# A change to a kernel

A Trainium2 kernel in raw Bass. Each change is traced through the code before it is run; then its result is given, and at the end why.

## The inputs

The reference program's inputs, by name, type and shape:

~~~text
L0_attn_input_embeddings: float32 [8, 256, 128]
L0_attn_token_ids: int32 [2, 256]
L0_attn_w_qkv: float32 [384, 128]
L0_attn_b_qkv: float32 [384]
L0_attn_w_out: float32 [128, 128]
L0_attn_b_out: float32 [128]
L0_ffn_fc1_A: float32 [32, 128, 64]
L0_ffn_fc1_B: float32 [32, 64, 512]
L0_ffn_fc2_A: float32 [32, 512, 64]
L0_ffn_fc2_B: float32 [32, 64, 128]
L0_ffn_fc1_logits: float32 [32]
L0_ffn_fc2_logits: float32 [32]
~~~

## The kernel

This version passes the check below.

~~~python
from contextlib import ExitStack
import concourse.bass as bass
from concourse import mybir
F32 = mybir.dt.float32
F32R = mybir.dt.float32r
BF16 = mybir.dt.bfloat16
ALU = mybir.AluOpType
ACT = mybir.ActivationFunctionType
AX = mybir.AxisListType
P = 128
B, S, D = 8, 256, 128
H, HD = 16, 8
WIN = 16
HALO = WIN // 2
QB = 32
KW = QB + WIN
NQ = 4
BLOCKS = S // QB
NWIN = BLOCKS + 1
XW = NWIN * QB
TILES = S // P
F = 512
FI = F // P
NP, R = 32, 64
CH = NP * R // P
PAIR = 2
PAIRS = 2 * CH // PAIR
WARM = 6
KK = P // R
LAST = ((0, 1), (2,), (3,))
GT = 4
GROUPS = B * TILES // GT
EPS = 1e-5
SCALE = float(HD) ** -0.5
FIRST_CHUNKS = 3
C_BQKV, C_QM, C_LG, C_END = 0, 3, 7, 7 + 2 * NP
W_V, W_BAND, W_PICK, W_END = 0, D, D + 3 * KW, 2 * D + 3 * KW
def block_kernel(nc, x, xt, w_qk_t, small, v_masks, late, weights, out):
    x_v = x.rearrange("b (t p) d -> p (b t) d", p=P)
    out_v = out.rearrange("b (t p) d -> p (b t) d", p=P)
    weights_v = weights.rearrange("(c p) f -> p c f", p=P)
    with ExitStack() as ctx:
        def sb(name, shape, dt=F32):
            return ctx.enter_context(nc.sbuf_tensor(name, shape, dt))
        def sem(name):
            return ctx.enter_context(nc.semaphore(name))
        small_sb = sb("small_sb", [P, C_END])
        bqkv = small_sb[:, C_BQKV:C_QM]
        qm = small_sb[:, C_QM:C_LG]
        lg = small_sb[:, C_LG:C_END].rearrange("p (n k) -> p n k", n=2)
        v_masks_sb = sb("v_masks_sb", [P, W_END])
        wvT = v_masks_sb[:, W_V:W_BAND].rearrange("p (u e) -> p u e", u=NQ)
        band_f = v_masks_sb[:, W_BAND:W_PICK].rearrange("p (n k) -> p n k", n=3)
        pick_f = v_masks_sb[:, W_PICK:W_END]
        late_sb = sb("late_sb", [P, 3 * P])
        woutT = late_sb[:, 0:D]
        ident = late_sb[:, D:2 * D]
        bout = late_sb[:, 2 * D:3 * D]
        wqkT = sb("wqkT", [P, 2, D])
        pick_bf = sb("pick_bf", [P, P], BF16)
        band_bf = sb("band_bf", [P, BLOCKS, KW], BF16)
        bqm = sb("bqm", [P, NQ])
        row_bias = sb("row_bias", [P, D])
        xT = sb("xT", [P, B, XW])
        qx = sb("qx", [P, BLOCKS, NQ, QB])
        kx = sb("kx", [P, S + WIN])
        vx = sb("vx", [P, 2, NWIN, NQ, NQ, HD + 1])
        top = sb("top", [P, NQ, BLOCKS])
        pr = sb("pr", [P, NQ, BLOCKS, 2 * QB])
        pT = sb("pT", [P, 2, NQ, BLOCKS, 2, QB])
        rden = sb("rden", [P, BLOCKS * NQ])
        cx = sb("cx", [P, BLOCKS, NQ * HD])
        cT = sb("cT", [P, BLOCKS, QB])
        z = sb("z", [P, TILES, D])
        stats = sb("stats", [P, TILES, 6])
        mv = sb("mv", [P, TILES, 2])
        rstd = sb("rstd", [P, TILES])
        xr = sb("xr", [P, B * TILES, D])
        x1 = sb("x1", [P, B * TILES, D])
        x1h = sb("x1h", [P, B * S], F32R)
        x1l = sb("x1l", [P, B * S], F32R)
        lmax = sb("lmax", [P, 2])
        lsh = sb("lsh", [P, 2, NP])
        lexp = sb("lexp", [P, 2, NP])
        lsum = sb("lsum", [P, 2])
        linv = sb("linv", [P, 2])
        wcol = sb("wcol", [P, 2 * CH])
        parts = sb("parts", [P, 2 * CH, D + F])
        w1h = sb("w1h", [P, F], F32R)
        w1l = sb("w1l", [P, F], F32R)
        w2t = sb("w2t", [P, F])
        w2 = sb("w2", [P, FI, D])
        hT = sb("hT", [P, FI, GT * P])
        zz = sb("zz", [P, GT, D])
        stats2 = sb("stats2", [P, GT, 6])
        mv2 = sb("mv2", [P, GT, 2])
        veps2 = sb("veps2", [P, GT])
        rstd2 = sb("rstd2", [P, GT])
        yo = sb("yo", [P, 2, GT, D])
        warm = sb("warm", [P, 1])
        warm_in = sb("warm_in", [P, 512], BF16)
        epsc = sb("epsc", [P, GT])
        halfc = sb("halfc", [P, GT])
        ps = ctx.enter_context(nc.psum_tensor("ps", [P, 8, 512], F32))
        s_ps = ps[:, 0:NQ, 0:BLOCKS * KW]
        v_ps = ps[:, 5, 0:NWIN * NQ * HD]
        y_ps = ps[:, 5, 0:S]
        xt_ps = ps[:, 4, 0:S]
        cx_ps = ps[:, 6, 0:BLOCKS * NQ * (HD + 1)]
        w_ps = ps[:, 7, :]
        w2_ps = ps[:, 7, :]
        h_ps = [ps[:, i, :] for i in range(FI)]
        ff_ps = ps[:, 6, :]
        fl_ps = [ps[:, 4 + t, 0:D] for t in range(GT)]
        def q_ps(b):
            return ps[:, 6, 0:S] if b == 1 else ps[:, 4, 0:S]
        def k_ps(b):
            return ps[:, 7, 0:S] if b == 0 else ps[:, 6, S:2 * S] if b == 1 else ps[:, 4, S:2 * S]
        wqk_loaded = sem("wqk_loaded")
        small_loaded = sem("small_loaded")
        v_masks_loaded = sem("v_masks_loaded")
        late_loaded = sem("late_loaded")
        xT_loaded = [sem(f"xT_loaded{b}") for b in range(B)]
        xr_loaded = [sem(f"xr_loaded{b}") for b in range(B)]
        chunk_loaded = [sem(f"chunk_loaded{n}") for n in range(PAIR)]
        stored = [sem(f"stored{n}") for n in range(2)]
        warm_made = sem("warm_made")
        warmed = sem("warmed")
        xT_cleared = sem("xT_cleared")
        kx_cleared = sem("kx_cleared")
        pr_cleared = sem("pr_cleared")
        vx_cleared = sem("vx_cleared")
        vx_ones = sem("vx_ones")
        consts_made = sem("consts_made")
        masks_made = sem("masks_made")
        bqm_made = sem("bqm_made")
        rowb_ready = sem("rowb_ready")
        rowb_made = sem("rowb_made")
        lg_step = sem("lg_step")
        lg_exp = sem("lg_exp")
        wcol_made = sem("wcol_made")
        nar_scaled = sem("nar_scaled")
        x_biased = sem("x_biased")
        qk_ready = sem("qk_ready")
        qk_placed = sem("qk_placed")
        v_ready = sem("v_ready")
        v_placed = sem("v_placed")
        scored = sem("scored")
        max_found = sem("max_found")
        shifted = sem("shifted")
        exp_done = sem("exp_done")
        p_turned = sem("p_turned")
        attended = sem("attended")
        den_inverted = sem("den_inverted")
        normalised = sem("normalised")
        cx_turned = sem("cx_turned")
        y_ready = sem("y_ready")
        z_added = sem("z_added")
        stats_made = sem("stats_made")
        mv_made = sem("mv_made")
        var_eps = sem("var_eps")
        rstd_made = sem("rstd_made")
        x1_centred = sem("x1_centred")
        x1_made = sem("x1_made")
        x1_turned = sem("x1_turned")
        x1T_copied = sem("x1T_copied")
        x1T_split = sem("x1T_split")
        composed = sem("composed")
        w1_copied = sem("w1_copied")
        w1_split = sem("w1_split")
        w2t_copied = sem("w2t_copied")
        w2_ready = sem("w2_ready")
        w2_copied = sem("w2_copied")
        h_ready = sem("h_ready")
        h_done = sem("h_done")
        ff_ready = sem("ff_ready")
        tile_ready = sem("tile_ready")
        zz_made = sem("zz_made")
        stats2_made = sem("stats2_made")
        mv2_made = sem("mv2_made")
        var2_eps = sem("var2_eps")
        rstd2_made = sem("rstd2_made")
        yo_made = sem("yo_made")
        block = ctx.enter_context(nc.Block())
        @block.sync
        def _(sp):
            sp.dma_start(wqkT[:, :, :], w_qk_t.rearrange("d (n m) -> d n m", n=2)).then_inc(wqk_loaded, 16)
            sp.dma_start(v_masks_sb[:, :], v_masks).then_inc(v_masks_loaded, 16)
            def load_xT(b):
                sp.dma_start(xT[:, b, HALO:HALO + S], xt[:, b, :]).then_inc(xT_loaded[b], 16)
            def load_xr(b):
                ts = slice(b * TILES, (b + 1) * TILES)
                sp.dma_start(xr[:, ts, :], x_v[:, ts, :]).then_inc(xr_loaded[b], 16)
            def load_chunk(c):
                if c >= PAIR:
                    sp.wait_ge(chunk_loaded[c % PAIR], 16 * (c // PAIR))
                sp.dma_start(parts[:, c, :], weights_v[:, c, :]).then_inc(chunk_loaded[c % PAIR], 16)
            load_xT(1)
            load_chunk(0)
            load_chunk(1)
            load_xT(2)
            load_xr(0)
            for c in range(2, 2 * CH):
                load_chunk(c)
                if c % 4 == 0 and c // 4 + 2 < B:
                    load_xT(c // 4 + 2)
                if c % 4 == 2 and c // 4 + 1 < B:
                    load_xr(c // 4 + 1)
            for g in range(GROUPS - 1):
                sp.wait_ge(yo_made, GT * (g + 1))
                sp.dma_start(out_v[:, g * GT:(g + 1) * GT, :], yo[:, g % 2, :, :]).then_inc(stored[g % 2], 16)
            g = GROUPS - 1
            for tiles in LAST:
                a, e = tiles[0], tiles[-1] + 1
                sp.wait_ge(yo_made, GT * g + e)
                sp.dma_start(out_v[:, g * GT + a:g * GT + e, :], yo[:, g % 2, a:e, :]).then_inc(stored[g % 2], 16)
            sp.wait_ge(stored[0], 16 * GROUPS // 2)
            sp.wait_ge(stored[1], 16 * (GROUPS // 2 - 1 + len(LAST)))
        @block.tensor
        def _(pe):
            done_chunks = [0]
            def project(b):
                if b == 0:
                    pe.wait_ge(wqk_loaded, 16)
                elif b >= 2:
                    pe.wait_ge(qk_placed, (NQ + 1) * (b if b > 2 else 1))
                pe.wait_ge(xT_loaded[b], 16)
                if b >= 5:
                    pe.wait_ge(x1T_split, b - 4)
                xb = xT[:, b, HALO:HALO + S]
                pe.matmul(q_ps(b), wqkT[:, 0, :], xb, start=True, stop=True).then_inc(qk_ready, 1)
                pe.matmul(k_ps(b), wqkT[:, 1, :], xb, start=True, stop=True).then_inc(qk_ready, 1)
            def values(b):
                if b == 0:
                    pe.wait_ge(v_masks_loaded, 16)
                    pe.wait_ge(xT_cleared, 2)
                if b >= 1:
                    pe.wait_ge(v_placed, NQ * b)
                if b >= 2:
                    pe.wait_ge(z_added, b - 1)
                for m in range(NWIN):
                    for u in range(NQ):
                        mm = pe.matmul(v_ps[QB * u:QB * (u + 1), m * NQ * HD:(m + 1) * NQ * HD],
                                       xT[:, b, m * QB:(m + 1) * QB], wvT[:, u, :], start=True, stop=True)
                mm.then_inc(v_ready, 1)
            def scores(b):
                if b == 0:
                    pe.wait_ge(masks_made, 4)
                    pe.wait_ge(kx_cleared, 1)
                else:
                    pe.wait_ge(shifted, 2 * b)
                pe.wait_ge(qk_placed, (NQ + 1) * (b + 1))
                for j in range(NQ):
                    r = slice(QB * j, QB * (j + 1))
                    pe.matmul(s_ps[:, j, :], pick_bf[r, :], band_bf[r, :, :], start=True, stop=False,
                              skip_group_check=True)
                for m in range(BLOCKS):
                    for j in range(NQ):
                        r = slice(QB * j, QB * (j + 1))
                        mm = pe.matmul(s_ps[:, j, m * KW:(m + 1) * KW], qx[r, m, :, :], kx[r, m * QB:m * QB + KW],
                                       start=False, stop=(m == BLOCKS - 1), skip_group_check=True)
                        if m == BLOCKS - 1 and j % 2 == 1:
                            mm.then_inc(scored, 1)
            def attend(b, half):
                if half == 0:
                    pe.wait_ge(p_turned, 2 * (b + 1))
                    pe.wait_ge(v_placed, NQ * (b + 1))
                    if b == 0:
                        pe.wait_ge(vx_ones, 2 * NQ)
                    else:
                        pe.wait_ge(normalised, b)
                for m in range(half * BLOCKS // 2, (half + 1) * BLOCKS // 2):
                    for j in range(NQ):
                        o = cx_ps[QB * j:QB * (j + 1), m * NQ * (HD + 1):(m + 1) * NQ * (HD + 1)]
                        for w in range(2):
                            mm = pe.matmul(o, pT[:, b % 2, j, m, w, :], vx[:, b % 2, m + w, j, :, :],
                                           start=(w == 0), stop=(w == 1))
                if half == 1:
                    mm.then_inc(attended, 1)
            def project_out(b):
                if b > 0:
                    pe.wait_ge(z_added, b)
                pe.wait_ge(v_placed, NQ * min(b + 2, B))
                pe.wait_ge(cx_turned, b + 1)
                for t in range(TILES):
                    mm = pe.matmul(y_ps[:, t * D:(t + 1) * D], cT[:, t * GT:(t + 1) * GT, :],
                                   woutT[:, :], start=True, stop=True)
                mm.then_inc(y_ready, 1)
            def turn_x1(b):
                if b > 0:
                    pe.wait_ge(x1T_split, b)
                pe.wait_ge(qk_placed, (NQ + 1) * min(b + 5, B))
                pe.wait_ge(x1_made, b + 1)
                for t in range(TILES):
                    mm = pe.transpose(xt_ps[:, t * P:(t + 1) * P], x1[:, b * TILES + t, :], ident[:, :])
                mm.then_inc(x1_turned, 1)
            def compose(count):
                for c in range(done_chunks[0], done_chunks[0] + count):
                    if c % PAIR == 0:
                        pe.wait_ge(nar_scaled, c // PAIR + 1)
                    if c == CH:
                        pe.wait_ge(w1_split, 1)
                    mm = pe.matmul(w_ps, parts[:, c, 0:D], parts[:, c, D:], start=(c % CH == 0), stop=(c % CH == CH - 1),
                                   skip_group_check=True)
                    if c % CH == CH - 1:
                        mm.then_inc(composed, 1)
                done_chunks[0] += count
            def ff_in(g, i):
                f = slice(i * P, (i + 1) * P)
                tokens = slice(g * GT * P, (g + 1) * GT * P)
                pe.wait_ge(x1T_split, 2 * (g + 1))
                if g > 0:
                    pe.wait_ge(h_done, FI * (g - 1) + i + 1)
                pe.matmul(h_ps[i], w1h[:, f], x1h[:, tokens], start=True, stop=False)
                pe.matmul(h_ps[i], w1h[:, f], x1l[:, tokens], start=False, stop=False)
                pe.matmul(h_ps[i], w1l[:, f], x1h[:, tokens], start=False, stop=True).then_inc(h_ready, 1)
            def ff_out(g, i):
                pe.wait_ge(h_done, FI * g + i + 1)
                for t in range(GT):
                    mm = pe.matmul(ff_ps[:, t * D:(t + 1) * D], hT[:, i, t * P:(t + 1) * P], w2[:, i, :],
                                   start=(i == 0 and t == 0), stop=(i == FI - 1), skip_group_check=True)
                return mm
            def ff_tile(g, t, i):
                pe.wait_ge(h_done, FI * g + i + 1)
                return pe.matmul(fl_ps[t], hT[:, i, t * P:(t + 1) * P], w2[:, i, :],
                                 start=(i == 0), stop=(i == FI - 1))
            pe.wait_ge(warm_made, 1)
            for n in range(WARM):
                pe.matmul(ps[:, 0, :], warm_in[:, 0:P], warm_in[:, :], start=True, stop=True)
            project(0)
            values(0)
            project(1)
            scores(0)
            compose(FIRST_CHUNKS)
            project(2)
            pe.wait_ge(late_loaded, 16)
            pe.wait_ge(qk_placed, 2 * (NQ + 1))
            pe.matmul(ps[:, 6, 0:D], bqkv[:, 2:3].broadcast_to([P, P]), woutT[:, :],
                      start=True, stop=True).then_inc(rowb_ready, 1)
            for b in range(B - 1):
                scores(b + 1)
                if b >= 1:
                    project_out(b - 1)
                else:
                    compose(1)
                    pe.wait_ge(rowb_made, 1)
                compose(1)
                attend(b, 0)
                compose(1)
                if b >= 2:
                    turn_x1(b - 2)
                attend(b, 1)
                compose(1)
                values(b + 1)
                compose(1)
                if b + 3 < B:
                    project(b + 3)
            b = B - 1
            pe.wait_ge(shifted, 2 * B)
            ff_in(0, 0)
            ff_in(0, 1)
            project_out(b - 1)
            attend(b, 0)
            attend(b, 1)
            turn_x1(b - 2)
            pe.wait_ge(w2t_copied, 1)
            for i in range(FI):
                mm = pe.transpose(w2_ps[:, i * D:(i + 1) * D], w2t[:, i * P:(i + 1) * P], ident[:, :])
            mm.then_inc(w2_ready, 1)
            ff_in(0, 2)
            ff_in(0, 3)
            project_out(b)
            pe.wait_ge(w2_copied, 1)
            pe.wait_ge(normalised, B)
            for i in range(FI):
                mm = ff_out(0, i)
            mm.then_inc(ff_ready, 1)
            turn_x1(B - 2)
            for g in range(1, GROUPS - 1):
                ff_in(g, 0)
                ff_in(g, 1)
                ff_in(g, 2)
                pe.wait_ge(zz_made, g)
                ff_out(g, 0)
                if g == 1:
                    turn_x1(B - 1)
                ff_in(g, 3)
                ff_out(g, 1)
                ff_out(g, 2)
                ff_out(g, 3).then_inc(ff_ready, 1)
            g = GROUPS - 1
            for i in range(FI):
                ff_in(g, i)
            pe.wait_ge(zz_made, g)
            for t in range(GT):
                ff_tile(g, t, 0)
            for t in range(GT):
                ff_tile(g, t, 1)
                ff_tile(g, t, 2)
                ff_tile(g, t, 3).then_inc(tile_ready, 1)
        @block.scalar
        def _(act):
            act.dma_start(xT[:, 0, HALO:HALO + S], xt[:, 0, :]).then_inc(xT_loaded[0], 16)
            act.dma_start(small_sb[:, :], small).then_inc(small_loaded, 16)
            act.dma_start(late_sb[:, :], late).then_inc(late_loaded, 16)
            act.wait_ge(warm_made, 1)
            act.activation(warm[:, :], warm_in[:, 0:1], ACT.Exp).then_inc(warmed, 1)
            def place_q(b):
                act.wait_ge(qk_ready, 2 * b + 1)
                if b > 0:
                    act.wait_ge(scored, 2 * b)
                for u in range(NQ):
                    act.activation(qx[:, :, u, :], q_ps(b).rearrange("p (m q) -> p m q", q=QB), ACT.Identity,
                                   bias=bqm[:, u:u + 1],
                                   scale=qm[:, u:u + 1]).then_inc(qk_placed, 1)
            def place_k(b):
                act.wait_ge(qk_ready, 2 * (b + 1))
                act.activation(kx[:, HALO:HALO + S], k_ps(b), ACT.Identity,
                               bias=bqkv[:, 1:2]).then_inc(qk_placed, 1)
            def place_v(b):
                act.wait_ge(v_ready, b + 1)
                for u in range(NQ):
                    r = slice(QB * u, QB * (u + 1))
                    act.activation(vx[r, b % 2, :, :, u, 0:HD],
                                   v_ps[r, :].rearrange("p (m j d) -> p m j d", m=NWIN, j=NQ),
                                   ACT.Copy).then_inc(v_placed, 1)
            def exponentials(b, n):
                act.wait_ge(shifted, 2 * b + n + 1)
                p = pr[:, 2 * n:2 * n + 2, :, 0:KW].rearrange("p c m k -> p (c m) k")
                act.activation(p, p, ACT.Exp).then_inc(exp_done, 1)
            def copy_x1T(b):
                act.wait_ge(x1_turned, b + 1)
                act.activation(x1h[:, b * S:(b + 1) * S], xt_ps, ACT.Copy).then_inc(x1T_copied, 1)
            def gelu(g, i):
                act.wait_ge(h_ready, FI * g + i + 1)
                if g > 0:
                    act.wait_ge(ff_ready, g)
                act.activation(hT[:, i, :], h_ps[i], ACT.Gelu_apprx_tanh).then_inc(h_done, 1)
            act.wait_ge(bqm_made, 1)
            place_q(0)
            act.wait_ge(lg_step, 2)
            act.activation(lexp[:, :, :], lsh[:, :, :], ACT.Exp).then_inc(lg_exp, 1)
            act.wait_ge(vx_cleared, 2)
            place_v(0)
            act.wait_ge(kx_cleared, 1)
            for b in range(-1, B - 1):
                if b == 3:
                    act.wait_ge(composed, 1)
                    act.activation(w1h[:, :], w_ps, ACT.Copy).then_inc(w1_copied, 1)
                if b + 2 < B:
                    place_q(b + 2)
                exponentials(b + 1, 0)
                if b + 2 < B:
                    place_k(b + 2)
                if b >= 2:
                    copy_x1T(b - 2)
                exponentials(b + 1, 1)
                if b >= 0:
                    place_v(b + 1)
            act.wait_ge(composed, 2)
            act.activation(w2t[:, :], w_ps, ACT.Copy).then_inc(w2t_copied, 1)
            gelu(0, 0)
            gelu(0, 1)
            copy_x1T(B - 3)
            act.wait_ge(w2_ready, 1)
            act.activation(w2[:, :, :].rearrange("p i d -> p (i d)"), w2_ps, ACT.Copy).then_inc(w2_copied, 1)
            gelu(0, 2)
            gelu(0, 3)
            copy_x1T(B - 2)
            for g in range(1, GROUPS):
                gelu(g, 0)
                if g == 1:
                    copy_x1T(B - 1)
                for i in range(1, FI):
                    gelu(g, i)
        @block.vector
        def _(dve):
            dve.memset(warm_in[:, :], 0.0).then_inc(warm_made, 1)
            dve.memset(xT[:, :, 0:HALO], 0.0).then_inc(xT_cleared, 1)
            dve.memset(xT[:, :, HALO + S:], 0.0).then_inc(xT_cleared, 1)
            dve.memset(kx[:, :], 0.0).then_inc(kx_cleared, 1)
            dve.memset(pr[:, :, :, KW:].rearrange("p c m k -> p (c m) k"), 0.0).then_inc(pr_cleared, 1)
            dve.wait_ge(small_loaded, 16)
            dve.tensor_scalar(bqm[:, :], qm, bqkv[:, 0:1], None, ALU.mult).then_inc(bqm_made, 1)
            dve.tensor_reduce(lmax[:, :], lg, AX.X, ALU.max).then_inc(lg_step, 1)
            dve.wait_ge(lg_step, 1)
            dve.tensor_tensor(lsh[:, :, :], lg, lmax[:, :].unsqueeze(2).broadcast_to([P, 2, NP]),
                              ALU.subtract).then_inc(lg_step, 1)
            dve.wait_ge(qk_ready, 2)
            dve.wait_ge(kx_cleared, 1)
            dve.tensor_scalar(kx[:, HALO:HALO + S], k_ps(0), bqkv[:, 1:2], None, ALU.add).then_inc(qk_placed, 1)
            dve.wait_ge(lg_exp, 1)
            dve.tensor_reduce(lsum[:, :], lexp[:, :, :], AX.X, ALU.add).then_inc(lg_step, 1)
            dve.wait_ge(lg_step, 3)
            dve.reciprocal(linv[:, :], lsum[:, :]).then_inc(lg_step, 1)
            dve.wait_ge(lg_step, 4)
            dve.tensor_tensor(wcol[:, :].rearrange("p (n c) -> p n c", n=2), lexp[:, :, 0:CH],
                              linv[:, :].unsqueeze(2).broadcast_to([P, 2, CH]), ALU.mult).then_inc(wcol_made, 1)
            dve.wait_ge(vx_cleared, 2)
            for n in range(2):
                for u in range(NQ):
                    dve.memset(vx[QB * u:QB * (u + 1), n, :, :, u, HD], 1.0).then_inc(vx_ones, 1)
            dve.wait_ge(pr_cleared, 1)
            def shift(b, n):
                s4 = s_ps[:, 2 * n:2 * n + 2, :].rearrange("p c (m k) -> p c m k", k=KW)
                t3 = top[:, 2 * n:2 * n + 2, :]
                dve.wait_ge(scored, 2 * b + n + 1)
                dve.tensor_reduce(t3, s4, AX.X, ALU.max).then_inc(max_found, 1)
                dve.wait_ge(max_found, 2 * b + n + 1)
                dve.tensor_tensor(pr[:, 2 * n:2 * n + 2, :, 0:KW], s4,
                                  t3.unsqueeze(3).broadcast_to([P, 2, BLOCKS, KW]),
                                  ALU.subtract).then_inc(shifted, 1)
            def turn_p(b, n):
                dve.wait_ge(exp_done, 2 * b + n + 1)
                dve.transpose(pT[:, b % 2, 2 * n:2 * n + 2, :, :, :].rearrange("p c m w q -> p (c m w q)"),
                              pr[:, 2 * n:2 * n + 2, :, :].rearrange("p c m k -> p (c m k)")).then_inc(p_turned, 1)
            def normalise(b):
                c3 = cx_ps.rearrange("p (g e) -> p g e", e=HD + 1)
                dve.wait_ge(attended, b + 1)
                dve.reciprocal(rden[:, :], c3[:, :, HD]).then_inc(den_inverted, 1)
                dve.wait_ge(den_inverted, b + 1)
                dve.tensor_tensor(cx[:, :, :].rearrange("p m (u d) -> p (m u) d", u=NQ), c3[:, :, 0:HD],
                                  rden[:, :].unsqueeze(2).broadcast_to([P, BLOCKS * NQ, HD]),
                                  ALU.mult).then_inc(normalised, 1)
                dve.wait_ge(normalised, b + 1)
                if b > 0:
                    dve.wait_ge(y_ready, b)
                dve.transpose(cT[:, :, :].rearrange("p m q -> p (m q)"),
                              cx[:, :, :].rearrange("p m e -> p (m e)")).then_inc(cx_turned, 1)
            def add_residual(b):
                dve.wait_ge(y_ready, b + 1)
                dve.wait_ge(x_biased, b + 1)
                if b > 0:
                    dve.wait_ge(x1_centred, b)
                dve.tensor_tensor(z[:, :, :], y_ps.rearrange("p (t d) -> p t d", t=TILES),
                                  xr[:, b * TILES:(b + 1) * TILES, :], ALU.add).then_inc(z_added, 1)
                dve.wait_ge(z_added, b + 1)
                for t in range(TILES):
                    dve.bn_stats(stats[:, t, :], z[:, t, :]).then_inc(stats_made, 1)
            def moments(b):
                dve.wait_ge(stats_made, TILES * (b + 1))
                for t in range(TILES):
                    dve.bn_aggr(mv[:, t, :], stats[:, t, :]).then_inc(mv_made, 1)
            def split_x1T(b):
                dve.wait_ge(x1T_copied, b + 1)
                s_ = slice(b * S, (b + 1) * S)
                dve.tensor_tensor(x1l[:, s_], xt_ps, x1h[:, s_], ALU.subtract).then_inc(x1T_split, 1)
            def add_eps(g, a, e):
                dve.wait_ge(mv2_made, GT * g + e)
                dve.tensor_scalar(veps2[:, a:e], mv2[:, a:e, 1], EPS, None, ALU.add).then_inc(var2_eps, 1)
            def finish(g):
                dve.wait_ge(ff_ready, g + 1)
                if g > 0:
                    dve.wait_ge(yo_made, GT * g)
                dve.tensor_tensor(zz[:, :, :], ff_ps.rearrange("p (t d) -> p t d", t=GT),
                                  x1[:, g * GT:(g + 1) * GT, :], ALU.add).then_inc(zz_made, 1)
                dve.wait_ge(zz_made, g + 1)
                for t in range(GT):
                    dve.bn_stats(stats2[:, t, :], zz[:, t, :]).then_inc(stats2_made, 1)
                dve.wait_ge(stats2_made, GT * (g + 1))
                for t in range(GT):
                    dve.bn_aggr(mv2[:, t, :], stats2[:, t, :]).then_inc(mv2_made, 1)
                add_eps(g, 0, GT)
                if g >= 2:
                    dve.wait_ge(stored[g % 2], 16 * (g // 2))
                dve.wait_ge(rstd2_made, g + 1)
                for t in range(GT):
                    scale_tile(g, t)
            def scale_tile(g, t):
                dve.tensor_scalar(yo[:, g % 2, t, :], zz[:, t, :], mv2[:, t, 0:1], rstd2[:, t:t + 1],
                                  ALU.subtract, ALU.mult).then_inc(yo_made, 1)
            for b in range(-1, B - 1):
                if b >= 1:
                    normalise(b - 1)
                if b == 3:
                    dve.wait_ge(w1_copied, 1)
                    dve.tensor_tensor(w1l[:, :], w_ps, w1h[:, :], ALU.subtract).then_inc(w1_split, 1)
                shift(b + 1, 0)
                if b >= 1:
                    add_residual(b - 1)
                shift(b + 1, 1)
                turn_p(b + 1, 0)
                if b == -1:
                    dve.wait_ge(rowb_ready, 1)
                    dve.tensor_tensor(row_bias[:, :], ps[:, 6, 0:D], bout, ALU.add).then_inc(rowb_made, 1)
                if b >= 1:
                    moments(b - 1)
                if b >= 2:
                    split_x1T(b - 2)
                turn_p(b + 1, 1)
            normalise(B - 2)
            add_residual(B - 2)
            normalise(B - 1)
            moments(B - 2)
            split_x1T(B - 3)
            add_residual(B - 1)
            moments(B - 1)
            split_x1T(B - 2)
            finish(0)
            split_x1T(B - 1)
            for g in range(1, GROUPS - 1):
                finish(g)
            g = GROUPS - 1
            dve.wait_ge(yo_made, GT * g)
            for tiles in LAST:
                for t in tiles:
                    dve.wait_ge(tile_ready, t + 1)
                    dve.tensor_tensor(zz[:, t, :], fl_ps[t], x1[:, g * GT + t, :], ALU.add).then_inc(zz_made, 1)
                for t in tiles:
                    dve.wait_ge(zz_made, g + t + 1)
                    dve.bn_stats(stats2[:, t, :], zz[:, t, :]).then_inc(stats2_made, 1)
                for t in tiles:
                    dve.wait_ge(stats2_made, GT * g + t + 1)
                    dve.bn_aggr(mv2[:, t, :], stats2[:, t, :]).then_inc(mv2_made, 1)
                add_eps(g, tiles[0], tiles[-1] + 1)
            dve.wait_ge(stored[g % 2], 16 * (g // 2))
            for n, tiles in enumerate(LAST):
                dve.wait_ge(rstd2_made, g + n + 1)
                for t in tiles:
                    scale_tile(g, t)
        @block.gpsimd
        def _(pool):
            pool.memset(vx[:, 0, :, :, :, :], 0.0).then_inc(vx_cleared, 1)
            pool.memset(vx[:, 1, :, :, :, :], 0.0).then_inc(vx_cleared, 1)
            pool.memset(epsc[:, :], EPS).then_inc(consts_made, 1)
            pool.memset(halfc[:, :], -0.5).then_inc(consts_made, 1)
            pool.wait_ge(v_masks_loaded, 16)
            pool.tensor_copy(band_bf[:, 0, :], band_f[:, 0, :]).then_inc(masks_made, 1)
            pool.tensor_copy(band_bf[:, 1:BLOCKS - 1, :],
                             band_f[:, 1:2, :].broadcast_to([P, BLOCKS - 2, KW])).then_inc(masks_made, 1)
            pool.tensor_copy(band_bf[:, BLOCKS - 1, :], band_f[:, 2, :]).then_inc(masks_made, 1)
            pool.tensor_copy(pick_bf[:, :], pick_f).then_inc(masks_made, 1)
            def scale_pair(i):
                cs = slice(i * PAIR, (i + 1) * PAIR)
                for n in range(PAIR):
                    pool.wait_ge(chunk_loaded[n], 16 * (i + 1))
                pool.tensor_tensor(parts[:, cs, 0:D], parts[:, cs, 0:D],
                                   wcol[:, cs].unsqueeze(2).broadcast_to([P, PAIR, D]),
                                   ALU.mult).then_inc(nar_scaled, 1)
            def bias_x(b):
                pool.wait_ge(xr_loaded[b], 16)
                xb = xr[:, b * TILES:(b + 1) * TILES, :]
                pool.tensor_tensor(xb, xb, row_bias[:, :].unsqueeze(1).broadcast_to([P, TILES, D]),
                                   ALU.add).then_inc(x_biased, 1)
            def normalise_z(b):
                x1b = x1[:, b * TILES:(b + 1) * TILES, :]
                pool.wait_ge(mv_made, TILES * (b + 1))
                if b > 0:
                    pool.wait_ge(x1_made, b)
                pool.tensor_tensor(rstd[:, :], mv[:, :, 1], epsc[:, 0:TILES], ALU.add).then_inc(var_eps, 1)
                pool.wait_ge(var_eps, b + 1)
                pool.tensor_tensor(rstd[:, :], rstd[:, :], halfc[:, 0:TILES], ALU.pow).then_inc(rstd_made, 1)
                pool.tensor_tensor(x1b, z[:, :, :], mv[:, :, 0:1].broadcast_to([P, TILES, D]),
                                   ALU.subtract).then_inc(x1_centred, 1)
                pool.wait_ge(rstd_made, b + 1)
                pool.wait_ge(x1_centred, b + 1)
                pool.tensor_tensor(x1b, x1b, rstd[:, :].unsqueeze(2).broadcast_to([P, TILES, D]),
                                   ALU.mult).then_inc(x1_made, 1)
            pool.wait_ge(wcol_made, 1)
            scale_pair(0)
            scale_pair(1)
            pool.wait_ge(rowb_made, 1)
            bias_x(0)
            scale_pair(2)
            scale_pair(3)
            pool.wait_ge(consts_made, 2)
            for b in range(B):
                if b + 1 < B:
                    bias_x(b + 1)
                for i in (2 * b + 4, 2 * b + 5):
                    if i < PAIRS:
                        scale_pair(i)
                if b >= 1:
                    normalise_z(b - 1)
            normalise_z(B - 1)
            for g in range(GROUPS - 1):
                pool.wait_ge(var2_eps, g + 1)
                if g > 0:
                    pool.wait_ge(yo_made, GT * g)
                pool.tensor_tensor(rstd2[:, :], veps2[:, :], halfc[:, :], ALU.pow).then_inc(rstd2_made, 1)
            g = GROUPS - 1
            pool.wait_ge(yo_made, GT * g)
            for n, tiles in enumerate(LAST):
                c = slice(tiles[0], tiles[-1] + 1)
                pool.wait_ge(var2_eps, g + n + 1)
                pool.tensor_tensor(rstd2[:, c], veps2[:, c], halfc[:, c], ALU.pow).then_inc(rstd2_made, 1)
def shape_constants():
    import numpy as np
    eye = np.eye(P, dtype=np.float32)
    r = np.arange(P)[:, None] % QB
    pick = (r == (np.arange(P)[None, :] % QB)).astype(np.float32)
    w = np.arange(KW)[None, :]
    band = np.stack([(w >= r) & (w <= r + WIN) & (w >= HALO),
                     (w >= r) & (w <= r + WIN),
                     (w >= r) & (w <= r + WIN) & (w < KW - HALO)], axis=1)
    band = np.where(band, 0.0, -1e30).astype(np.float32)
    qmask = ((np.arange(P)[:, None] // HD) % NQ == np.arange(NQ)[None, :]) * SCALE
    return eye, pick, band.reshape(P, 3 * KW), qmask.astype(np.float32)
def kernel(**inputs):
    import numpy as np
    import concourse.bacc as bacc
    from concourse.bass_utils import run_bass_kernel_spmd
    eye, pick, band, qmask = shape_constants()
    x = np.asarray(inputs["L0_attn_input_embeddings"])
    w_qkv = np.asarray(inputs["L0_attn_w_qkv"])
    lg = np.stack([np.asarray(inputs["L0_ffn_fc1_logits"]), np.asarray(inputs["L0_ffn_fc2_logits"])])
    lg_rows = np.stack([np.concatenate([lg[:, k::KK], lg[:, 1 - k::KK]], axis=1) for k in range(KK)])
    narrow = np.concatenate([np.asarray(inputs["L0_ffn_fc1_A"]).transpose(0, 2, 1).reshape(NP * R, D),
                             np.asarray(inputs["L0_ffn_fc2_B"]).reshape(NP * R, D)])
    wide = np.concatenate([np.asarray(inputs["L0_ffn_fc1_B"]).reshape(NP * R, F),
                           np.asarray(inputs["L0_ffn_fc2_A"]).transpose(0, 2, 1).reshape(NP * R, F)])
    w_v_t = w_qkv[2 * D:].T.reshape(D, NQ, NQ, HD).transpose(0, 2, 1, 3).reshape(D, D)
    rows = {
        "x": x,
        "x_t": x.transpose(2, 0, 1),
        "w_qk_t": w_qkv[:2 * D].T,
        "small": np.concatenate([np.asarray(inputs["L0_attn_b_qkv"]).reshape(3, D).T, qmask,
                                 np.repeat(lg_rows.reshape(KK, 2 * NP), R, axis=0)], axis=1),
        "v_masks": np.concatenate([w_v_t, band, pick], axis=1),
        "late": np.concatenate([np.asarray(inputs["L0_attn_w_out"]).T, eye,
                                np.tile(np.asarray(inputs["L0_attn_b_out"])[None, :], (P, 1))], axis=1),
        "weights": np.concatenate([narrow, wide], axis=1),
    }
    arrays = {"in_" + n: np.ascontiguousarray(a) for n, a in rows.items()}
    nc = bacc.Bacc("TRN2", target_bir_lowering=False, num_devices=1)
    args = [nc.dram_tensor(n, a.shape, F32, kind="ExternalInput").ap() for n, a in arrays.items()]
    out = nc.dram_tensor("out", (B, S, D), F32, kind="ExternalOutput").ap()
    block_kernel(nc, *args, out)
    r = run_bass_kernel_spmd(nc, [arrays], core_ids=[0])
    return r.results[0]["out"]
~~~

## The check

Each version is built for the chip and then run in the instruction-level simulator with its race detector on. The run must end, and the outputs must be finite and agree with the reference within bounds. A version can fail by a data race, a semaphore race, a deadlock, NaN or inf, wrong values, a read of memory that it has not written, or a refusal by the build. The simulator fills memory that was never written with NaN and refuses most reads of bytes that still belong to an earlier tile.

## Change 1, to the kernel above

~~~diff
--- before.py
+++ after.py
@@ -24,8 +24,9 @@
 NP, R = 32, 64
 CH = NP * R // P
 PAIR = 2
+UNDER_WAY = 3
 PAIRS = 2 * CH // PAIR
-WARM = 6
+WARM = 9
 KK = P // R
 LAST = ((0, 1), (2,), (3,))
 GT = 4
@@ -122,7 +123,7 @@
         late_loaded = sem("late_loaded")
         xT_loaded = [sem(f"xT_loaded{b}") for b in range(B)]
         xr_loaded = [sem(f"xr_loaded{b}") for b in range(B)]
-        chunk_loaded = [sem(f"chunk_loaded{n}") for n in range(PAIR)]
+        chunk_loaded = [sem(f"chunk_loaded{n}") for n in range(UNDER_WAY)]
         stored = [sem(f"stored{n}") for n in range(2)]
         warm_made = sem("warm_made")
         warmed = sem("warmed")
@@ -185,6 +186,7 @@
         @block.sync
         def _(sp):
             sp.dma_start(wqkT[:, :, :], w_qk_t.rearrange("d (n m) -> d n m", n=2)).then_inc(wqk_loaded, 16)
+            sp.dma_start(small_sb[:, :], small).then_inc(small_loaded, 16)
             sp.dma_start(v_masks_sb[:, :], v_masks).then_inc(v_masks_loaded, 16)
             def load_xT(b):
                 sp.dma_start(xT[:, b, HALO:HALO + S], xt[:, b, :]).then_inc(xT_loaded[b], 16)
@@ -192,15 +194,17 @@
                 ts = slice(b * TILES, (b + 1) * TILES)
                 sp.dma_start(xr[:, ts, :], x_v[:, ts, :]).then_inc(xr_loaded[b], 16)
             def load_chunk(c):
-                if c >= PAIR:
-                    sp.wait_ge(chunk_loaded[c % PAIR], 16 * (c // PAIR))
-                sp.dma_start(parts[:, c, :], weights_v[:, c, :]).then_inc(chunk_loaded[c % PAIR], 16)
+                if c >= UNDER_WAY:
+                    sp.wait_ge(chunk_loaded[c % UNDER_WAY], 16 * (c // UNDER_WAY))
+                sp.dma_start(parts[:, c, :], weights_v[:, c, :]).then_inc(chunk_loaded[c % UNDER_WAY], 16)
             load_xT(1)
+            sp.wait_ge(xT_loaded[0], 16)
             load_chunk(0)
             load_chunk(1)
             load_xT(2)
+            load_chunk(2)
             load_xr(0)
-            for c in range(2, 2 * CH):
+            for c in range(3, 2 * CH):
                 load_chunk(c)
                 if c % 4 == 0 and c // 4 + 2 < B:
                     load_xT(c // 4 + 2)
@@ -329,8 +333,8 @@
                 pe.matmul(ps[:, 0, :], warm_in[:, 0:P], warm_in[:, :], start=True, stop=True)
             project(0)
             values(0)
+            scores(0)
             project(1)
-            scores(0)
             compose(FIRST_CHUNKS)
             project(2)
             pe.wait_ge(late_loaded, 16)
@@ -344,7 +348,7 @@
                 else:
                     compose(1)
                     pe.wait_ge(rowb_made, 1)
-                compose(1)
+                compose(2)
                 attend(b, 0)
                 compose(1)
                 if b >= 2:
@@ -352,7 +356,6 @@
                 attend(b, 1)
                 compose(1)
                 values(b + 1)
-                compose(1)
                 if b + 3 < B:
                     project(b + 3)
             b = B - 1
@@ -401,7 +404,6 @@
         @block.scalar
         def _(act):
             act.dma_start(xT[:, 0, HALO:HALO + S], xt[:, 0, :]).then_inc(xT_loaded[0], 16)
-            act.dma_start(small_sb[:, :], small).then_inc(small_loaded, 16)
             act.dma_start(late_sb[:, :], late).then_inc(late_loaded, 16)
             act.wait_ge(warm_made, 1)
             act.activation(warm[:, :], warm_in[:, 0:1], ACT.Exp).then_inc(warmed, 1)
@@ -632,8 +634,8 @@
             pool.tensor_copy(pick_bf[:, :], pick_f).then_inc(masks_made, 1)
             def scale_pair(i):
                 cs = slice(i * PAIR, (i + 1) * PAIR)
-                for n in range(PAIR):
-                    pool.wait_ge(chunk_loaded[n], 16 * (i + 1))
+                for c in range(i * PAIR, (i + 1) * PAIR):
+                    pool.wait_ge(chunk_loaded[c % UNDER_WAY], 16 * (c // UNDER_WAY + 1))
                 pool.tensor_tensor(parts[:, cs, 0:D], parts[:, cs, 0:D],
                                    wcol[:, cs].unsqueeze(2).broadcast_to([P, PAIR, D]),
                                    ALU.mult).then_inc(nar_scaled, 1)
~~~

### Trace

1. The hunks in order.
   - Constants: `UNDER_WAY = 3` is new, and `WARM` goes from 6 to 9 (bank 0).
   - `chunk_loaded` becomes a list of 3 semaphores.
   - SP issues the `small` load after `wqkT`.
   - `load_chunk` counts modulo `UNDER_WAY`.
   - SP waits for `xT_loaded[0]` before chunk 0, `load_chunk(2)` is issued before `load_xr(0)`, and the loop becomes `range(3, 2 * CH)`.
   - PE: `scores(0)` goes ahead of `project(1)` (banks 0-3 and 6).
   - PE: `compose(1)` before `attend(b, 0)` becomes `compose(2)`, and the one after `values(b + 1)` goes (bank 7).
   - ACT loses the `small` load.
   - Pool `scale_pair` waits per chunk, modulo `UNDER_WAY`.

2. `WARM = 9`: the extra matmuls write `ps[:, 0, :]` with `start=True, stop=True` from `warm_in`, after `pe.wait_ge(warm_made, 1)`. The next writers of bank 0 are the `scores(0)` matmuls on the same engine, and the Trainium skill's TensorE page states that matmuls start and complete in program order. Nobody reads bank 0 before `scored`. This closes.

3. Chunk semaphores: can a wait be met by the wrong increment? Chunk 3 waits for `chunk_loaded[0]` at 16*(3//3) = 16, so chunk 0 has landed in full. Chunk 16 waits for sem 1 at 80, which chunks 1, 4, 7, 10 and 13 give. Chunk 31 waits for sem 1 at 160 from ten earlier loads. One DMA per semaphore is in flight, so no partial counts mix, as the skill's DMA page requires. On Pool, pair 0 waits for sems 0 and 1 at 16; pair 1 waits for sem 2 at 16 and sem 0 at 32; pair 15 waits for chunk 30 on sem 0 at 176 and chunk 31 on sem 1 at 176. Sem 1 receives 11 loads, which makes 176. The counts agree.

4. The `small` load keeps `small_loaded` and its 16. DVE waits for it before `qm`, `bqkv` and `lg`. ACT reads `bqm` and `qm` after `bqm_made`, which follows that wait. PE reads `bqkv[:, 2:3]` after `qk_placed` 10, which follows the same chain. `sp.wait_ge(xT_loaded[0], 16)` is met by ACT's first DMA, which waits on nothing.

5. `scores(0)` ahead of `project(1)`: does something it waits for need `project(1)`? It waits for `masks_made` 4 (Pool, after `v_masks_loaded`), `kx_cleared` 1 and `qk_placed` 5. The five come from four `place_q(0)` activations, which need `qk_ready` 1 and `bqm_made`, and from the DVE `tensor_scalar` into `kx`, which needs `qk_ready` 2. Both `qk_ready` increments come from `project(0)`. Could increments for b = 1 fill the 5? `place_q(1)` waits for `scored` 2, which only `scores(0)` gives. `project(1)` writes bank 6, which nothing has used yet. There is no cycle and no collision here.

6. `compose` totals: 3 first chunks, then b = 0 takes 1 + 2 + 1 + 1 = 5, and b = 1..6 take 2 + 1 + 1 = 4 each, 24 in all. The sum is 32 = `2 * CH`. Chunk 15 comes in b = 2 after `attend(2, 1)`, so `composed` 1 is given there. Chunk 16 is the first of b = 3 and waits for `w1_split` 1, which DVE gives after `normalise(2)` (needing `attended` 3, given in b = 2) and ACT's `w1_copied`. Bank 7 is therefore read out before the start matmul of chunk 16. The even chunk 4b+6 now waits for `nar_scaled` 2b+4 before `attend(b, 1)`; for b = 0 that is chunk 6 and `scale_pair(3)`, whose predecessors are `rowb_made` and `bias_x(0)`. Neither needs `attend(0, 1)`.

7. The SP loop: does dropping trip c = 2 drop only `load_chunk(2)`? The body also holds
   `if c % 4 == 2 and c // 4 + 1 < B:` followed by `load_xr(c // 4 + 1)`.
   Before the change, trip c = 2 issued chunk 2 and then, since 2 % 4 = 2 and 0 + 1 < 8, `load_xr(1)`. The `load_xT` branch did not fire at c = 2. After the change the trips are:
   - c = 3: chunk 3 only.
   - c = 4: chunk 4 and `load_xT(3)`.
   - c = 6: chunk 6 and `load_xr(2)`.
   - c = 10: `load_xr(3)`.
   - c = 24: `load_xT(8)` is blocked by 8 < 8.
   - c = 26: `load_xr(7)`.
   - c = 30: 7 + 1 < 8 is false.
   - c = 31: chunk only.

   The straight part issues `load_xr(0)` alone. So `load_xr` runs for 0, 2, 3, 4, 5, 6 and 7. Every `load_xT` index is still covered: 0 on ACT, 1 and 2 in front, 3 to 7 at c = 4, 8, 12, 16 and 20.

8. Who else could raise `xr_loaded[1]`? Its only increment is in `load_xr`: `sp.dma_start(xr[:, ts, :], x_v[:, ts, :]).then_inc(xr_loaded[b], 16)`. The diff adds no `load_xr(1)`, and no other queue writes `xr`. The semaphore stays at 0.

9. Who waits? Pool runs `scale_pair(0)`, `scale_pair(1)`, `bias_x(0)`, `scale_pair(2)`, `scale_pair(3)`, then loop trip b = 0 calls `bias_x(1)`, whose first line is `pool.wait_ge(xr_loaded[b], 16)` with b = 1. It never passes. `nar_scaled` stops at 4, so chunks 0 to 7 are composed and PE stops in b = 1 at chunk 8, which needs `nar_scaled` 5. `attend(1, 0)` is never issued, so `attended` stops at 1. DVE stops at `normalise(1)`. No `yo_made` arrives, so SP stays at its first store wait.

10. Is unwritten memory read first? `bias_x(1)` would read tiles 2 and 3 of `xr`, but its wait stands in front of that read, so NaN never enters. The work up to there (steps 3 to 6) shows no race in the moved accesses.

11. Weighing: the missing load of `xr` for b = 1 stops Pool on every schedule, and PE, DVE, ACT and SP follow it. The remaining edits close on their waits. The forecast is a hang, with Pool held at `xr_loaded[1]`.

Verdict before the run: it deadlocks (chance of passing: 2 in 100).

### Result

The version failed with a data race.

~~~text
PsumBankConflict: PSUM bank conflict (core 0): Activation READ(ps) and the earlier PE WRITE(ps) both use PSUM bank 6, partitions 0-31, and nothing orders them: the earlier instruction is PE instruction #85 and engine Activation is only synchronized with PE instructions through #84.
Prior Instruction I-240 :  PE Matmult out=[dt.float32@ps_set+3328:[[4096, 128], [1, 256]]] in=[dt.float32@xT_set+296:[[2304, 128], [1, 256]], dt.float32@wqkT_set+128:[[256, 128], [1, 128]]] start_tensor_calc=True stop_tensor_calc=True tile_size=(128, 128) tile_position=(0, 0)  update:S[qk_ready]++1
Current Instruction I-1668 : ACT Activation wait:S[scored]>=2 out=[dt.float32@qx_set:[[1024, 128], [128, 8], [1, 32]]] in=[dt.float32@ps_set+3072:[[4096, 128], [1, 256]], dt.float32@bqm_set:[[4, 128], [1, 1]], dt.float32@small_sb_set+3:[[71, 128], [1, 1]], 0] func=ActivationFunctionType.Identity  update:S[qk_placed]++1
~~~

## Trying a fix

Activation reads `ps` from 3072, `q_ps(1)`, while PE #85 writes 3328, `k_ps(1)`: both lie in bank 6. `place_q(1)` waits for `qk_ready` 3, which covers only #84, and for `scored` 2. That second wait covered #85 while `scores(0)` followed `project(1)`; moving `scores(0)` ahead removed the cover, which step 5 missed. The repair can supply `qk_ready` 4 before this read; raising the wait keeps the new order. For b = 0 the banks are 4 and 7; for b of 2 and up `project(b)` still precedes `scores(b - 1)`, so no other trip slips. Separately, steps 7 to 9 hold: `xr_loaded[1]` is never raised, a hang that this error preceded. `load_xr(1)` after `load_xr(0)` restores it.

~~~diff
--- before.py
+++ after.py
@@ -205,4 +205,5 @@
             load_chunk(2)
             load_xr(0)
+            load_xr(1)
             for c in range(3, 2 * CH):
                 load_chunk(c)
@@ -409,5 +410,5 @@
             act.activation(warm[:, :], warm_in[:, 0:1], ACT.Exp).then_inc(warmed, 1)
             def place_q(b):
-                act.wait_ge(qk_ready, 2 * b + 1)
+                act.wait_ge(qk_ready, 2 * b + (2 if b == 1 else 1))
                 if b > 0:
                     act.wait_ge(scored, 2 * b)
~~~

`qk_ready` 4 orders both `project(1)` matmuls before the read of bank 6. `project(1)` needs only `xT_loaded[1]`, so the wait adds no cycle, and later increments come after the counted ones in PE order. `load_xr(1)` gives `xr_loaded[1]` its single 16, so `bias_x(1)` passes, and the loop still begins `load_xr` at 2. The compose and chunk counts close. What remains is an unseen race in the later, not yet reached part, which is unlikely. Chance of passing: 90 in 100.

The patched version passed the check.

The run confirms that the two hunks together pass; neither was tested alone, and the patched version was not run on a chip. The wait for `qk_ready` 4 cures the conflict, since it orders the k matmul before the read. It gives up only the overlap of that matmul with `place_q(1)`. Moving `scores(0)` back would order them too, but undoes a line of the change.

## Why change 1 failed

The rule is the Trainium skill's PSUM page: a TensorE write and a ScalarE read of one bank and quadrant at once collide even at disjoint columns, with wrong data read. A run on a chip would be harmed if the two overlap; k is issued right behind q and no wait keeps them apart.

The second fault's rule: a semaphore waited on needs its increment. Before the change, trip c = 2 issued `load_xr(1)`.

The trace in hindsight. Step 5 went wrong. It asked whether moving `scores(0)` made a cycle or mixed increments, then ended "There is no cycle and no collision here." It checked only that `project(1)` writes an unused bank, and never asked what `act.wait_ge(scored, 2 * b)` used to cover. Setting `act.wait_ge(qk_ready, 2 * b + 1)` beside the two bank 6 expressions would have shown 3 against the needed 4. Step 10's statement that the moved accesses show no race is false for the same reason.

Steps 7 to 9 found a second fault that the code supports: `load_xr(1)` is never issued, so Pool would stay at `xr_loaded[1]`. The checker stopped on the bank conflict before that hang; the hang itself was not run. Step 11 forecast the hang alone because the conflict had been missed. Its sentence that the remaining edits close on their waits is false too, since the move of `scores(0)` leaves `place_q(1)` without a wait for the k matmul.

To carry over. When a block of matmuls is moved past another on PE, list each wait on the moved block's semaphore and recount which earlier matmuls it still covers, including those that write another part of the PSUM bank being read.
